# A change to a kernel

A Trainium2 kernel in raw Bass. Each change is traced through the code before it is run; then its result is given, and at the end why.

## The inputs

The reference program's inputs, by name, type and shape:

~~~text
L0_attn_x: float32 [8, 512, 128]
L0_attn_wq: float32 [128, 128]
L0_attn_wk: float32 [128, 128]
L0_attn_wv: float32 [128, 128]
L0_attn_wo: float32 [128, 128]
L0_ffn_Wg: float32 [8, 128]
L0_ffn_W1: float32 [8, 352, 128]
L0_ffn_W2: float32 [8, 128, 352]
L0_ffn_W3: float32 [8, 352, 128]
L1_attn_Wq: float32 [128, 128]
L1_attn_Wk: float32 [128, 128]
L1_attn_Wv: float32 [128, 128]
L1_attn_lambda_params: float32 [4]
L1_attn_g1: float32 [128]
L1_attn_g2: float32 [8]
L1_attn_g3: float32 [128]
L1_attn_W1: float32 [128, 128]
L1_attn_W2: float32 [128, 128]
L1_ffn_router_w: float32 [160, 128]
L1_ffn_expert_bias: float32 [160]
L1_ffn_w_gate: float32 [160, 64, 128]
L1_ffn_w_down: float32 [160, 128, 64]
L1_ffn_w_gate_shared: float32 [64, 128]
L1_ffn_w_down_shared: float32 [128, 64]
~~~

## The kernel

This version passes the check below. Parts that the changes do not touch are left out, as marked.

~~~python
import concourse.bass as bass
from concourse import mybir
from contextlib import ExitStack
import numpy as np
F32 = mybir.dt.float32
BF16 = mybir.dt.bfloat16
I32, U32 = mybir.dt.int32, mybir.dt.uint32
ALU = mybir.AluOpType
ACT = mybir.ActivationFunctionType
AX = mybir.AxisListType
P = 128
D = 128
NB = 8
L = 512
T = L // P
H = 16
HD = D // H
HA = HD + 1
E0, HID0 = 8, 352
U0 = E0 * HID0 // P
E1, INTER = 160, 64
TOPK1 = 8
LAG = 2
RH = 3
TILES = E1 + NB * L * TOPK1 // P
Q = 4
GROUPS = 2 * -(-TILES // (2 * Q * NB))
NG = GROUPS * NB
NJ = NG * Q
# ... lines 30 to 35 left out
PER_BATCH = dict(
# ... lines 37 to 40 left out
    gT0_ready=1, pT0_ready=1, p0_ps=1, x1_ready=1, xn1_ready=1, xn1T_ps=1, xn1T_ready=1, lg1_ps=1,
    lg1a_ready=1, lg1b_ready=1, probs_ready=1, chosen_ready=1, rank_ps=1, ranka_read=1, rankb_read=1, run_ready=1,
    places_ready=1, idx_ready=1,
    g_ps=U0, up_ps=U0, b_ps=U0, silu_ready=U0, hu_ready=U0, hw_ready=U0, down_done=U0 - 1, acc_done=1,
# ... lines 45 to 60 stand in the diff
        self.readers = {}
    def value(self, name, count):
        if self.reg is None:
            return count
        return (self.reg - self.first) * self.sems[name][1] + count
    def next(self, name, by=1):
        self.count[name] += by
        for names in self.readers.values():
            if name in names:
                names.remove(name)
        return self.sems[name][0], self.value(name, self.count[name])
    def lag(self, name, by):
        c = self.count[name] + 1 - by
        return None if c <= 0 and self.reg is None else (self.sems[name][0], self.value(name, c))
    def bank(self, bank):
        return [self.next(n) for n in list(self.readers.pop(bank, []))]
    def loop(self, reg, first):
        self.reg, self.first, self.entry = reg, first, dict(self.count)
    def loop_end(self, trips):
        for n, (_, per) in self.sems.items():
            got = self.count[n] - self.entry[n]
            assert got in (0, per), f"{n}: {got} events in the loop's body, {per} declared"
            self.count[n] += got * (trips - 1)
        self.reg = None
# ... lines 85 to 90 left out
    for at, name in ((0, "qkv0"), (1, "rope"), (3, "qk_T"), (4, "qkT_copy"), (6, "scores_a"), (7, "mask_a"),
                     (9, "scores_b"), (10, "mask_b"), (11, "av"), (12, "o_norm"), (14, "o_T"), (14, "oT_copy")):
        STEPS.setdefault(31 + 13 * t + at, []).append((name, t))
RES = {"res_silu", "res_gate", "res_T", "res_add", "res_norm", "res_r1", "xn1_T", "xn1T_copy", "router1", "probs1",
       "topk1a", "topk1b", "rank", "place_a", "place_b", "place_c", "scatter"}
STEPS1 = {0: [("a1_T", T - 1), "a1T_copy"], 1: ["ffh1", "gelu1", "xg"], 2: ["ffo1", "s1"], 3: ["shared_up"],
          4: ["shared_down"]}
for t in range(T):
    if t:
        STEPS1.setdefault(3 * t + 1, []).append(("mix1c", t - 1))
        STEPS1.setdefault(3 * t + 2, []).append(("a1_T", t - 1))
    for at, name in ((1, "qkv1"), (1, "elu1"), (2, "mix1a"), (3, "mix1b")):
# ... lines 103 to 112 stand in the diff
    with ctx:
        def sb(name, shape, dt=F32):
            return ctx.enter_context(nc.sbuf_tensor(name, shape, dt))
        def dram(name, shape, dt=F32):
            return nc.dram_tensor(name, shape, dt, kind="Internal").ap()
        w1_0, w3_0 = sb("w1_0", [P, U0 * P]), sb("w3_0", [P, U0 * P])
        w2_0 = sb("w2_0", [P, U0, D])
        wg_1 = sb("wg_1", [P, E1 * INTER])
# ... lines 121 to 126 left out
        before, onesb = sb("before", [P, P], BF16), sb("onesb", [P, P], BF16)
# ... lines 128 to 131 left out
        neg_half, pause, ppause = sb("neg_half", [P, H]), sb("pause", [P, 1]), sb("ppause", [P, 1])
        xs, xn0, xn0Tn, xn0T = sb("xs", [P, T, D]), sb("xn0", [P, T, D]), sb("xn0Tn", [P, L]), sb("xn0T", [P, L])
# ... lines 134 to 139 left out
        qkT, qm, att = sb("qkT", [P, 2 * P]), sb("qm", [P, 4, P]), sb("att", [P, 4, 4 * P])
# ... lines 141 to 143 left out
        sT0n, sT0, gT, pT = sb("sT0n", [P, L]), sb("sT0", [P, L]), sb("gT", [P, L]), sb("pT", [P, L])
        hs, hw = sb("hs", [P, 2, L]), sb("hw", [P, RH, L])
        xr, x1n, xn1, xn1Tn = sb("xr", [P, T, D]), sb("x1n", [P, T, D]), sb("xn1", [P, T, D]), sb("xn1Tn", [P, L])
        ms1, r1, r1all, s8, s8all = sb("ms1", [P, T]), sb("r1", [P, T]), sb("r1all", [P, NB, T]), sb("s8", [P, T]), sb("s8all", [P, NB, T])
        pp = sb("pp", [P, 2, T, E1])
        place, pr = pp[:, 0, :, :], pp[:, 1, :, :]
        m8, p8 = sb("m8", [P, T, 8]), sb("p8", [P, T, 8])
        idxy = sb("idxy", [P, NB + 1, T * 8], U32)
        idx = sb("idx", [P, T * 8], U32)
        pr2 = attf[:, 0:T * E1].rearrange("p (t e) -> p t e", t=T)
        chosen = attf[:, T * E1:T * E1 * 3 // 2].bitcast(BF16).rearrange("p (t e) -> p t e", t=T)
        run, runn = sb("run", [P, E1]), sb("runn", [P, E1])
        pages, pagesn, new = sb("pages", [P, E1]), sb("pagesn", [P, E1]), sb("new", [P, E1])
        pagesi, ones1 = sb("pagesi", [P, E1], I32), sb("ones1", [P, E1])
        given = sb("given", [P, E1])
        shift, shiftn, dshift = sb("shift", [P, E1]), sb("shiftn", [P, E1]), sb("dshift", [P, E1])
# ... lines 160 to 167 stand in the diff
        mn1, mxq1, ex1, qk1, v1, qc1 = rA, rB, rr, qk, sb("v1", [P, D]), sb("qc1", [P, D])
        prodA = attf[:, 0:HD * D].rearrange("p (e d h) -> p e d h", e=HD, d=HD)
# ... lines 170 to 183 stand in the diff
        x1_d, s1_d, sh_d = dram("x1_d", (NB, P, T, D)), dram("s1_d", (NB, P, T, D)), dram("sh_d", (NB, P, T, D))
        xn1T_d, pp_d = dram("xn1T_d", (NB, P, L)), dram("pp_d", (NB, P, 2, T, E1))
        ps = {n: ctx.enter_context(nc.psum_tensor(n, [P, 512], F32)) for n in ("G0", "G1", "B", "V", "ACC", "U", "X0", "X1")}
        G, B, V = [ps["G0"], ps["G1"]], ps["B"], ps["V"]
        ACC, U, X0, X1 = ps["ACC"], ps["U"], ps["X0"], ps["X1"]
        sems = {n: (ctx.enter_context(nc.semaphore(n)), LINKS.get(n, per)) for n, per in PER_BATCH.items()}
        sem = {n: s for n, (s, _) in sems.items()}
        loaded = {n: ctx.enter_context(nc.semaphore(f"{n}_loaded")) for n in ("small", "f0", "w1", "zeros", "tab")}
        once = {n: ctx.enter_context(nc.semaphore(n)) for n in ("const_ready", "zero_ready", "coef_in", "coef_exp", "half_in", "half_ps",
# ... lines 193 to 198 left out
        out_v = out.rearrange("(b t p) d -> b p t d", b=NB, p=P)
        block = ctx.enter_context(nc.Block())
        def layer0(seen, fori, f0):
            f0(-1, False, {"pre"})
            f0(0, True, {"pre"})
            f0(1, True, {"res", "pre"})
            f0(2, True, {"res", "pre"})
            with fori(3, NB - 1) as g:
                seen.loop(g, 3)
                f0(g, True, {"res", "pre"})
# ... lines 209 to 222 stand in the diff
        def settled(eng, seen, name, by=1):
            if seen.count[name]:
                eng.wait_ge(sem[name], seen.value(name, seen.count[name]))
            seen.next(name, by)
        @block.sync
        def _(sp):
            seen = Seen(sems)
            def load(dst, src, name):
                sp.dma_start(dst, src).then_inc(sem[name], 16)
            load(xs[:], x_v[0], "x_loaded")
            load(xr[:], x_v[0], "xr_loaded")
            for t, n in small:
                sp.dma_start(t[:], a[n]).then_inc(loaded["small"], 16)
# ... lines 236 to 243 stand in the diff
                if "res" in want:
                    sp.wait_ge(*seen.next("x1_ready"))
                    load(x1_d[b - 1], x1n[:], "x1_stored")
                    if not (isinstance(b, int) and b >= NB):
                        load(xr[:], x_v[b], "xr_loaded")
                if "pre" in want:
                    sp.wait_ge(*seen.next("xn0_ready"))
                    if more_x:
                        load(xs[:], x_v[b + 2], "x_loaded")
                if "res" in want:
                    sp.wait_ge(*seen.next("xn1T_ready"))
                    load(xn1T_d[b - 1], xn1Tn[:], "xn1T_stored")
                    sp.wait_ge(*seen.next("places_ready"))
# ... lines 257 to 261 left out
            with sp.Fori(3, NB - 2) as g:
                seen.loop(g, 3)
                f0(g, True, {"res", "pre"})
                seen.loop_end(NB - 5)
            f0(NB - 2, True, {"res", "pre"}, more_x=False)
            f0(NB - 1, True, {"res"})
            f0(NB, False, {"res"})
# ... lines 269 to 278 stand in the diff
            rows_v = rows.rearrange("(g q p) d -> g p q d", q=Q, p=P)
            def load_rows(n, par):
                done(sp, "xt_ps", n - 2)
                load(xg[:, par, :, :], rows_v[n], f"rows{par}_loaded")
            y_v = y_d.rearrange("(g q p) d -> g p q d", q=Q, p=P)
            def store_y(n, par):
# ... lines 285 to 291 stand in the diff
                        settled(sp, seen, "xg_ready")
                        settled(sp, seen, "sg_ps")
                        load(xin[:], xn1T_d[b], "xin_loaded")
                    load_rows(n, u % 2)
                    if not (isinstance(b, int) and n < LAGY):
                        store_y(n - LAGY, (u - LAGY) % 2)
# ... lines 298 to 322 stand in the diff
            def reuse(bank):
                for s, v in seen.bank(bank):
                    pe.wait_ge(s, v)
            def transposes(bank, src, name):
                for t in range(T):
                    last = nc.tensor.transpose(ps[bank][:, t * P:(t + 1) * P], src(t), ident[:])
                last.then_inc(sem[name], 1)
# ... lines 330 to 334 left out
            def s_router0(t):
                pe.wait_ge(*seen.next("xn0T_ready"))
                reuse("X1")
                for t in range(T):
                    last = nc.tensor.matmul(X1[:, t * E0:(t + 1) * E0], xn0Tn[:, t * P:(t + 1) * P], wr0[:], start=True, stop=True)
                last.then_inc(sem["lg0_ps"], 1)
                seen.readers["X1"] = ["e0_in"]
            def s_cw0_T(t):
# ... lines 343 to 345 left out
                for t in range(T):
                    last = nc.tensor.transpose(xb[0:3 * E0, t * P:(t + 1) * P],
                                               cwp0[:, t, :, :].rearrange("p a e -> p (a e)"), identb[:])
                last.then_inc(sem["cw0T_ps"], 1)
# ... lines 350 to 384 left out
            def s_av(t):
# ... lines 386 to 390 left out
                for h in range(H):
                    last = nc.tensor.matmul(V[:, h * HA:(h + 1) * HA], att[:, h // 4, (h % 4) * P:(h % 4 + 1) * P], vaug[:, h, :],
# ... lines 393 to 415 left out
            def s_router1(t):
# ... lines 417 to 419 left out
                for t in range(T):
                    bank = (X0, V)[t // 2]
                    last = nc.tensor.matmul(bank[:, (t % 2) * E1:(t % 2 + 1) * E1], xn1Tn[:, t * P:(t + 1) * P], wr1[:],
# ... lines 423 to 425 left out
            def s_rank(t):
# ... lines 427 to 434 left out
                for t in range(T):
                    last = nc.tensor.matmul(V[:, 0:E1], onesb[:], chosen[:, t, :], start=(t == 0), stop=(t == T - 1))
# ... lines 437 to 455 left out
            def s_shared_down(t):
                pe.wait_ge(*seen.next("sg_ready"))
                reuse("X1")
                for t in range(T):
                    last = nc.tensor.matmul(X1[:, t * P:(t + 1) * P], sg[0:INTER, t * P:(t + 1) * P], wds[:], start=True, stop=True)
                last.then_inc(sem["sh_ps"], 1)
# ... lines 462 to 467 left out
            def s_ffo1(t):
                pe.wait_ge(*seen.next("gl_ready"))
                reuse("X0")
                for t in range(T):
                    last = nc.tensor.matmul(X0[:, t * P:(t + 1) * P], gl[:, t * P:(t + 1) * P], wf2[:], start=True, stop=True)
                last.then_inc(sem["o1_ps"], 1)
                seen.readers["X0"] = ["s1_ready"]
            steps = {n[2:]: f for n, f in locals().items() if n.startswith("s_")}
            def others(table, u, want):
                for name, t in beside(table, u, want):
                    if name in steps:
                        steps[name](t)
            def f0(b, units, want):
                if isinstance(b, int) and b == 0:
                    pe.wait_ge(loaded["f0"], 48)
                if units:
                    pe.wait_ge(*seen.next("rot_ready"))
                for s in range(4 * (U0 + LAG)):
                    u, part = divmod(s, 4)
                    if units and u < U0 and part == 0:
# ... lines 488 to 490 left out
                        nc.tensor.matmul(G[u % 2][:, :], w1_0[:, u * P:(u + 1) * P], xn0T[:], start=True, stop=True).then_inc(sem["g_ps"], 1)
                        seen.next("g_ps")
                    if units and u < U0 and part == 1:
# ... lines 494 to 496 left out
                        nc.tensor.matmul(U[:, :], w3_0[:, u * P:(u + 1) * P], xn0T[:], start=True, stop=True).then_inc(sem["up_ps"], 1)
# ... lines 498 to 514 left out
            pe.wait_ge(loaded["small"], 16 * len(small))
            pe.wait_ge(once["const_ready"], 1)
            layer0(seen, pe.Fori, f0)
            pe.wait_ge(once["half_in"], 1)
            for bank in ("X0", "X1", "V"):
                reuse(bank)
            for k in range(JB):
                last = nc.tensor.matmul(X0[:, k * P:(k + 1) * P], parj[:, k:k + 1].broadcast_to([P, P]), ident[:], start=True, stop=True)
# ... lines 523 to 533 stand in the diff
                def has(k):
                    return k in stages and not (isinstance(b, int) and b == 0 and u < k)
                if has(0):
                    pe.wait_ge(sem[f"rows{u % 2}_loaded"], (b * (GROUPS // 2) + u // 2 + 1) * 16)
                    done(pe, "xt_ready", n - 1)
                    for q in range(Q):
                        last = nc.tensor.transpose(G[0][:, q * P:(q + 1) * P], xg[:, u % 2, q, :], ident[:])
                    last.then_inc(sem["xt_ps"], 1)
                if has(1):
                    done(pe, "xt_ready", n - 1)
                    done(pe, "gt_ready", n - 2)
                    at = columns(0, n - 1, (E1 - 1) * INTER)
                    for q in range(Q):
                        last = nc.tensor.matmul(B[:, q * INTER:(q + 1) * INTER], xgTt[:, q * P:(q + 1) * P],
                                                wg_1[:, bass.ds(at[q], INTER)], start=True, stop=True)
                    last.then_inc(sem["gt_ps"], 1)
                if has(2):
                    done(pe, "gt_ready", n - 2)
                    done(pe, "ht_ready", n - 3)
                    for q in range(Q):
                        last = nc.tensor.transpose(V[:, q * P:(q + 1) * P], h1d[:, q, :, :].rearrange("p a i -> p (a i)"), ident[:])
                    last.then_inc(sem["ht_ps"], 1)
                if has(3):
                    done(pe, "ht_ready", n - 3)
                    done(pe, "y_ready", n - 4)
                    at = columns(1, n - 3, (E1 // 2 - 1) * D)
                    for q in range(Q):
# ... lines 561 to 575 stand in the diff
            def copy(dst, src, after, name):
                if after:
                    act.wait_ge(*seen.next(after))
                nc.scalar.activation(dst, src, ACT.Copy).then_inc(sem[name], 1)
            def s_xn0T_copy(t):
                settled(act, seen, "rot_ready")
# ... lines 582 to 598 left out
            def s_res_silu(t):
                act.wait_ge(*seen.next("acc_done"))
                nc.scalar.activation(gT[:], ACC[:, :], ACT.Silu).then_inc(sem["gT0_ready"], 1)
# ... lines 602 to 604 left out
            def s_probs1(t):
                act.wait_ge(*seen.next("lg1a_ready"))
                act.wait_ge(*seen.next("lg1b_ready"))
                nc.scalar.activation(pr, place, ACT.Sigmoid).then_inc(sem["probs_ready"], 1)
# ... lines 609 to 613 left out
            def s_shared_up(t):
                act.wait_ge(*seen.next("sg_ps"))
                nc.scalar.activation(sg[0:INTER, :], U[0:INTER, :], ACT.Silu).then_inc(sem["sg_ready"], 1)
            def s_shared_down(t):
                act.wait_ge(*seen.next("sh_ps"))
                settled(act, seen, "sh_stored", 16)
                nc.scalar.activation(shb[:], X1[:, :].rearrange("p (t d) -> p t d", t=T), ACT.Copy).then_inc(sem["sh_ready"], 1)
# ... lines 621 to 626 stand in the diff
            steps = {n[2:]: f for n, f in locals().items() if n.startswith("s_")}
            def others(table, u, want):
                for name, t in beside(table, u, want):
                    if name in steps:
                        steps[name](t)
            def f0(b, units, want):
                for s in range(4 * U0):
                    u, part = divmod(s, 4)
                    if units and part == (1 if s > 4 else 1):
# ... lines 636 to 638 left out
                        nc.scalar.activation(hs[:, u % 2, :], G[u % 2][:, :], ACT.Silu).then_inc(sem["silu_ready"], 1)
# ... lines 640 to 642 left out
            act.wait_ge(once["coef_in"], 2)
            nc.scalar.activation(lw[:, 2:4], lw[:, 0:2], ACT.Exp).then_inc(once["coef_exp"], 1)
            layer0(seen, act.Fori, f0)
            def group(n, b, u, stages):
# ... lines 647 to 652 left out
                if has(1):
                    done(act, "gt_ps", n - 1)
                    done(act, "ht_ps", n - 2)
                    nc.scalar.activation(h1d[:], B[:, 0:Q * INTER].rearrange("p (q i) -> p q i", q=Q).unsqueeze(2)
                                         .broadcast_to([P, Q, 2, INTER]), ACT.Silu).then_inc(sem["gt_ready"], 1)
                if has(3):
                    done(act, "y_ps", n - 3)
                    par = (u - 3) % 2 if u < 10 ** 6 else (n - 3) % 2
                    if not (isinstance(b, int) and b == 0 and u < 5):
# ... lines 662 to 681 stand in the diff
            def rsqrt(v, name="rsq"):
                pool.wait_ge(*seen.next(name + "_in"))
                nc.gpsimd.tensor_tensor(v, v, neg_half[:, 0:v.shape[1]], ALU.pow).then_inc(sem[name + "_ready"], 1)
            def waited(name):
                if seen.count[name]:
                    pool.wait_ge(sem[name], seen.value(name, seen.count[name]))
                seen.next(name)
                nc.gpsimd.tensor_tensor(ppause[:], neg_half[:, 0:1], neg_half[:, 0:1], ALU.mult).then_inc(sem[name], 1)
# ... lines 690 to 695 left out
            def s_scatter(t):
                pool.wait_ge(*seen.next("idx_ready"))
                waited("pool_link")
                for t in range(T):
# ... lines 700 to 711 stand in the diff
                            steps[name](t)
            nc.gpsimd.memset(x1n[:], 0.0).then_inc(once["zero_ready"], 1)
            nc.gpsimd.memset(neg_half[:], -0.5).then_inc(once["neg_ready"], 1)
# ... lines 715 to 740 stand in the diff
            LK = ["dve_link"]
            def link(ins):
                seen.next(LK[0])
# ... lines 744 to 750 stand in the diff
            def ask(ins, name="rsq"):
                ins.then_inc(sem[name + "_in"], 1)
                seen.next(name + "_in")
# ... lines 754 to 763 left out
            def norm_take(src, dst, name):
                take()
                for t in range(T):
                    last = nc.vector.tensor_scalar(dst[:, t, :], src[:, t, :], mv[:, t, 0:1], rs[:, t:t + 1], ALU.subtract, ALU.mult)
                last.then_inc(sem[name], 1)
# ... lines 769 to 781 left out
            def s_exp0(t):
# ... lines 783 to 786 left out
                nc.vector.tensor_tensor(l0[:], lgt, mx0[:].unsqueeze(2).broadcast_to([P, T, E0]), ALU.subtract).then_inc(sem["e0_in"], 1)
# ... lines 788 to 856 left out
            bres = [0]
# ... lines 858 to 925 left out
            def s_place_b(t):
# ... lines 927 to 934 left out
                for i, (bank, done_) in enumerate(((X0, "ranka_read"), (X1, "rankb_read"))):
                    nc.vector.tensor_tensor(place[:, 2 * i:2 * i + 2, :], bank[:, 0:2 * E1].rearrange("p (t e) -> p t e", t=2),
                                            base[:].unsqueeze(1).broadcast_to([P, 2, E1]), ALU.add).then_inc(sem[done_], 1)
# ... lines 938 to 945 left out
                nc.vector.tensor_tensor(place, place, chosen, ALU.mult).then_inc(sem["places_ready"], 1)
            def s_place_c(t):
# ... lines 948 to 954 left out
                nc.vector.tensor_scalar(idx[:], p8f, -1.0, None, ALU.add).then_inc(sem["idx_ready"], 1)
# ... lines 956 to 970 left out
            def s_mix1a(t):
                dve.wait_ge(*seen.next("mx1_ready"))
                dve.wait_ge(*seen.next("ex1_ready"))
                nc.vector.scalar_tensor_tensor(qk1[:], ex1[:], -1.0, mxq1[:], ALU.add, ALU.add).then_inc(sem["k1_ready"], 1)
# ... lines 975 to 995 left out
            def s_mix1b(t):
# ... lines 997 to 1001 left out
                link(nc.vector.scalar_tensor_tensor(sq1[:], a1[:], 1.0, a1[:], ALU.mult, ALU.mult, accum_out=rd1[:]))
                join()
                ask(nc.vector.tensor_scalar(rd1[:], rd1[:], 1.0 / D, RMS_EPS, ALU.mult, ALU.add), "rsq1")
            def s_mix1c(t):
                take("rsq1")
                sqf = sq1[:].rearrange("p h d -> p (h d)")
# ... lines 1008 to 1013 stand in the diff
                nc.vector.tensor_tensor(s1b[:], a1b[:], X0[:, :].rearrange("p (t d) -> p t d", t=T), ALU.add).then_inc(sem["s1_ready"], 1)
            steps = {n[2:]: f for n, f in locals().items() if n.startswith("s_")}
            def others(table, u, want):
                for name, t in beside(table, u, want):
                    if name in steps:
# ... lines 1019 to 1025 stand in the diff
                    dve.wait_ge(*seen.next("cw0T_ready"))
                    settled(dve, seen, "acc_done")
                    link(nc.vector.tensor_copy(cw0T[:], cw0Tn[:]))
                    nc.vector.tensor_copy(xn0T[:], xn0Tn[:]).then_inc(sem["rot_ready"], 1)
                for s in range(4 * U0):
                    u, part = divmod(s, 4)
                    if units and part == 2:
# ... lines 1033 to 1039 left out
                        nc.vector.tensor_tensor(hw[:, u % RH, :], hs[:, u % 2, :], B[:, :], ALU.mult).then_inc(sem["hw_ready"], 1)
                    if units and s == 4:
                        dve.wait_ge(*seen.next("sT0_ready"))
                        if "res" in want:
                            dve.wait_ge(sem["pT0_ready"], seen.value("pT0_ready", seen.count["pT0_ready"] + 1))
# ... lines 1045 to 1050 left out
            dve.wait_ge(loaded["small"], 16 * len(small))
# ... lines 1052 to 1055 left out
            nc.vector.memset(vaug[:], 1.0).then_inc(once["const_ready"], 1)
            lm = lam[:].rearrange("p (a b) -> p a b", b=2)
            nc.vector.tensor_tensor(lw[:, 0:2], lm[:, :, 0], lm[:, :, 1], ALU.mult).then_inc(once["coef_in"], 1)
            link(nc.vector.memset(coef[:], SCALE1))
            nc.vector.tensor_scalar(g2r[:], g2r[:], 1.0 - LAMBDA_INIT, None, ALU.mult).then_inc(once["coef_in"], 1)
            dve.wait_ge(once["coef_exp"], 1)
# ... lines 1062 to 1076 left out
            nc.vector.tensor_scalar(tabi[:, 1, :], hj[:], float(D), None, ALU.mult).then_inc(once["tab_ready"], 1)
            nc.vector.scalar_tensor_tensor(parj[:], hj[:], -2.0, ej[:], ALU.mult, ALU.add).then_inc(once["half_in"], 1)
            dve.wait_ge(once["half_ps"], 1)
            nc.vector.tensor_scalar(half_of, X0[:, :], hid[:, 0:1], None, ALU.is_equal).then_inc(once["half_ready"], 1)
            dve.wait_ge(once["half_ready"], 1)
            dve.wait_ge(sem["scattered"], 16 * T * TOPK1 * NB)
            dve.wait_ge(sem["x1_stored"], 16 * NB)
            dve.wait_ge(sem["xn1T_stored"], 16 * NB)
            dve.wait_ge(sem["pp_stored"], 16 * NB)
            nc.vector.memset(pause[:], 0.0).then_inc(once["phase2"], 1)
            LK[0] = "dve_link2"
            def group(n, b, u):
                if isinstance(b, int) and b == 0 and u < 2:
                    return
                done(dve, "ht_ps", n - 2)
                done(dve, "y_ps", n - 3)
# ... lines 1093 to 1143 stand in the diff
    from concourse import mybir as _mybir
    from concourse.bass_utils import run_bass_kernel_spmd as _run
    i = {k: _np.asarray(v) for k, v in inputs.items()}
    f4 = _np.float32
# ... lines 1148 to 1152 left out
    def rows(v):
# ... lines 1154 to 1168 left out
        "w2_0": tiles(i["L0_ffn_W2"].transpose(0, 2, 1).reshape(-1, D), U0),
# ... lines 1170 to 1205 left out
~~~

## The check

Each version is built for the chip and then run in the instruction-level simulator with its race detector on. The run must end, and the outputs must be finite and agree with the reference within bounds. A version can fail by a data race, a semaphore race, a deadlock, NaN or inf, wrong values, a read of memory that it has not written, or a refusal by the build. The simulator fills memory that was never written with NaN and refuses most reads of bytes that still belong to an earlier tile. The race detector takes semaphore waits and drains, with what follows from them, as order. Queue order serves between TensorE's matmuls and transposes, except in the row-tile case below; on another engine it does not order a compute instruction's write after an earlier compute instruction's read, whatever the distance. It also counts as data races, when nothing orders them, two engines on one PSUM bank and 32-partition quadrant, reads included; two matmuls from different row tiles of one tiling mode into one bank and quadrant; and two Pool instructions in which different Q7 cores both read or both write the same 16 partitions, the cores being counted from each operand's start partition. A wait on an engine's compute instruction covers its earlier compute instructions. Most reads of SBUF or PSUM bytes last written under another tensor's name are refused, padding included.

## Change 1, to the kernel above

~~~diff
--- before.py
+++ after.py
@@ -45,16 +45,16 @@
     xg_ready=1, qkv1_ps=T, mn1_ready=T, mx1_ready=T, ex1_ready=T, v1_ready=T, k1_ready=T, prod1_ready=T, a1_ready=T,
     a1T_ps=T, a1T_ready=1, h1_ps=1, gl_ready=1, o1_ps=1, s1_ready=1, sg_ps=1, sg_ready=1, sh_ps=1, sh_ready=1,
     xt_ps=GROUPS, xt_ready=GROUPS, gt_ps=GROUPS, gt_ready=GROUPS, ht_ps=GROUPS, ht_ready=GROUPS, y_ps=GROUPS, y_ready=GROUPS,
-    idxc_ready=1, w8_ready=1, sum_ready=1, g1_ready=1, out_ready=1, gathered_used=T,
+    idxc_ready=1, w8_ready=2 * T, sum_ready=2, g1_ready=2, out_ready=2, gathered_used=2 * T,
     rsq_in=3 + 0, rsq_ready=3 + 0, rsq1_in=2 * T, rsq1_ready=2 * T,
     x_loaded=16, xr_loaded=16, x1_stored=16, xn1T_stored=16, pp_stored=16, scattered=16 * T * TOPK1,
     xin_loaded=16, s1_stored=16, sh_stored=16, rows0_loaded=16 * GROUPS // 2,
     rows1_loaded=16 * GROUPS // 2, y_stored=16 * GROUPS,
-    ppf_loaded=16, x1f_loaded=16, s1f_loaded=16, shf_loaded=16, gath0=16 * TOPK1 * T // 2, gath1=16 * TOPK1 * T // 2,
-    out_stored=16,
-    dve_link=0, dve_link2=0, dve_link3=0, pool_link=1, pool_link3=T,
+    ppf_loaded=16 * 2 * T, x1f_loaded=32, s1f_loaded=32, shf_loaded=32, gath0=16 * TOPK1 * T, gath1=16 * TOPK1 * T,
+    out_stored=32,
+    dve_link=0, dve_link2=0, dve_link3=0, pool_link=1, pool_link3=2 * T,
 )
-LINKS = dict(dve_link=105, dve_link2=41, dve_link3=42)
+LINKS = dict(dve_link=105, dve_link2=41, dve_link3=124)
 class Seen:
     def __init__(self, sems):
         self.sems, self.count, self.reg, self.first = sems, {n: 0 for n in sems}, None, 0
@@ -103,10 +103,31 @@
         STEPS1.setdefault(3 * t + at, []).append((name, t))
 STEPS1[GROUPS - 1] = [("mix1c", T - 1)]
 LATE = {("a1_T", T - 1), ("a1T_copy", 0), ("ffh1", 0), ("gelu1", 0), ("ffo1", 0), ("s1", 0)}
+FIRST_END = NB // 2
+ENDS = {0: [("load_pp", 0), ("load_pp", 1), ("weigh", 7), ("load_s1", 1), ("end_sum", 1)], 1: [("load_pp", 2), ("end_out", 1), "idxc"],
+        2: [("load_pp", 3), ("store_out", 1)], 5: [("load_rest", 0), ("load_s1", 0)], 8: [], 9: [("end_out", 0)],
+        10: [("store_out", 0)], 12: [("load_rest", 1)]}
+for i, (at, used) in enumerate(((2, 4), (3, 5), (5, 7), (6, 8), (8, 10), (9, 11), (11, 13), (12, None))):
+    ENDS.setdefault(at, []).append(("gather", i))
+    if used:
+        ENDS.setdefault(used, []).append(("weigh", i))
+    if i < T:
+        ENDS.setdefault(used + 1, []).append(("load_pp", T + i))
+ENDS[8].append(("end_sum", 0))
+LATE_END = {("weigh", 7), ("load_s1", 1), ("end_sum", 1), ("end_out", 1), ("store_out", 1)}
+ENDING = {"load_pp", "load_rest", "load_s1", "gather", "weigh", "end_sum", "end_out", "store_out", "idxc"}
+for at, names in ENDS.items():
+    STEPS1.setdefault(at, []).extend(names)
+def kind(name, t):
+    if name in RES:
+        return "res"
+    if name in ENDING:
+        return "late_end" if (name, t) in LATE_END else "end"
+    return "late" if (name, t) in LATE else "pre"
 def beside(table, u, want):
     for s in table.get(u, []):
         name, t = s if isinstance(s, tuple) else (s, 0)
-        if ("res" if name in RES else "late" if (name, t) in LATE else "pre") in want:
+        if kind(name, t) in want:
             yield name, t
 def build(nc, a, out):
     ctx = ExitStack()
@@ -160,8 +181,9 @@
         limit, base, scr = sb("limit", [P, E1]), sb("base", [P, E1]), sb("scr", [P, E1])
         cj, ej, hj, parj = sb("cj", [P, JB]), sb("ej", [P, JB]), sb("hj", [P, JB]), sb("parj", [P, JB])
         hji, tabi = sb("hji", [P, JB], I32), sb("tabi", [P, 2, JB], I32)
+        w2f = w2_0[:].rearrange("p u d -> p (u d)")
         half_of = qm[:].rearrange("p a b -> p (a b)")
-        tabs = hw[0:1, 0:2, :].bitcast(I32)
+        tabs = [w2f[0:1, 2048:2560].bitcast(I32), w3_0[0:1, 2048:2560].bitcast(I32)]
         xin, xgT, r1c = sb("xin", [P, L]), xn0, sb("r1c", [P, T])
         xgT = xn0[:].rearrange("p t d -> p (t d)")
         coef, lw = sb("coef", [P, HD]), sb("lw", [P, 4])
@@ -170,14 +192,15 @@
         prodB = attf[:, HD * D:2 * HD * D].rearrange("p (h d e) -> p h d e", h=H, d=HD)
         kv1, at1, sq1, ss1, rd1, a1 = sb("kv1", [P, HD, HD]), sb("at1", [P, H, HD]), sb("sq1", [P, H, HD]), sb("ss1", [P, H]), sb("rd1", [P, 1]), sb("a1", [P, H, HD])
         a1b, a1T, gl, s1b, sg, shb = xn1, oT, sT0, x1n, pT, xr
-        idxc = idx
+        idxc, s8c = sb("idxc", [P, 2, T * 8], U32), sb("s8c", [P, 2, T])
         xg = w1_0[:, 0:2 * Q * D].rearrange("p (r q d) -> p r q d", r=2, q=Q)
         h1d = w1_0[:, 2 * Q * D:3 * Q * D].rearrange("p (q s i) -> p q s i", q=Q, s=2)
         xgTt, hT, ys = xn0T, xn0Tn, hs
-        y8 = att[:].rearrange("p g c -> p (g c)").rearrange("p (r k d) -> p r k d", r=2, k=8)
-        w8, acc, g1, outs = sb("w8", [P, T, 8]), xs, gT, xn1
-        terms = wg_1[:, 0:T * TOPK1 * E1].rearrange("p (k e) -> p k e", e=E1)
-        x1f, s1f, shf = w3_0[:, 0:T * D].rearrange("p (t d) -> p t d", t=T), x1n, xr
+        y8 = w2f[:, 0:2048].rearrange("p (r k d) -> p r k d", r=2, k=8)
+        terms = hw[:].rearrange("p a b -> p (a b)")[:, 0:TOPK1 * E1].rearrange("p (k e) -> p k e", e=E1)
+        w8, g1 = sb("w8", [P, T, 8]), w1_0[:, 2048:2560]
+        acc = w1_0[:, 1536:2048].rearrange("p (t d) -> p t d", t=T)
+        x1f, s1f, shf, outs = (w3_0[:, i * T * D:(i + 1) * T * D].rearrange("p (t d) -> p t d", t=T) for i in range(4))
         rows = dram("rows", (NJ * P, D))
         y_d = dram("y_rows", (NG * Q * P, D))
         tab_d = dram("tile_table", (2, JB * P), I32)
@@ -209,14 +232,19 @@
                 seen.loop_end(NB - 4)
             f0(NB - 1, True, {"res"})
             f0(NB, False, {"res"})
-        def per_batch(seen, fori, f, first=0):
-            f(0)
-            with fori(1, NB) as b:
+        def layer1_passes(seen, fori, f):
+            f(0, {"pre"})
+            with fori(1, FIRST_END) as b:
                 seen.loop(b, 1)
-                f(b)
-                seen.loop_end(NB - 1)
-        def now(b):
-            return {"pre"} if isinstance(b, int) and b == 0 else {"late", "pre"}
+                f(b, {"pre", "late"})
+                seen.loop_end(FIRST_END - 1)
+            f(FIRST_END, {"pre", "late", "end"})
+            with fori(FIRST_END + 1, NB) as b:
+                seen.loop(b, FIRST_END + 1)
+                f(b, {"pre", "late", "end", "late_end"})
+                seen.loop_end(NB - FIRST_END - 1)
+        def ended(b, half):
+            return (b - FIRST_END) * 2 + half
         def done(eng, name, n):
             if not (isinstance(n, int) and n < 0):
                 eng.wait_ge(sem[name], n + 1)
@@ -236,8 +264,9 @@
             for t, n in ((w1_0, "w1_0"), (w3_0, "w3_0"), (w2_0, "w2_0")):
                 sp.dma_start(t[:], a[n]).then_inc(loaded["f0"], 16)
             sp.wait_ge(once["zero_ready"], 1)
-            sp.dma_start(rows.rearrange("(p j r) d -> p j (r d)", p=P, r=T), x1n[:].rearrange("p t d -> p (t d)").unsqueeze(1).broadcast_to([P, NJ // T, L]))\
-                .then_inc(loaded["zeros"], 16)
+            for r_d in (rows, y_d):
+                sp.dma_start(r_d.rearrange("(p j r) d -> p j (r d)", p=P, r=T), x1n[:].rearrange("p t d -> p (t d)").unsqueeze(1).broadcast_to([P, NJ // T, L]))\
+                    .then_inc(loaded["zeros"], 16)
             for t, n in ((wg_1, "wg_1"), (wd_1, "wd_1"), (wgs, "wgs"), (wds, "wds")):
                 sp.dma_start(t[:], a[n]).then_inc(loaded["w1"], 16)
             def f0(b, units, want, more_x=True):
@@ -269,10 +298,11 @@
             sp.wait_ge(once["tab_ready"], 1)
             sp.dma_start(tab_d.rearrange("f (k p) -> p f k", p=P), tabi[:], allow_slow_non_contiguous=True).then_inc(once["tab_out"], 16)
             sp.wait_ge(once["tab_out"], 16)
-            sp.dma_start(tabs, tab_d.rearrange("f (o j) -> o f j", o=1)).then_inc(loaded["tab"], 16)
-            sp.wait_ge(loaded["tab"], 16)
+            for f in range(2):
+                sp.dma_start(tabs[f], tab_d[f:f + 1, :]).then_inc(loaded["tab"], 16)
+            sp.wait_ge(loaded["tab"], 32)
             sp.wait_ge(sem["scattered"], 16 * T * TOPK1 * NB)
-            sp.wait_ge(loaded["zeros"], 16)
+            sp.wait_ge(loaded["zeros"], 32)
             sp.wait_ge(sem["x1_stored"], 16 * NB)
             sp.wait_ge(sem["xn1T_stored"], 16 * NB)
             sp.wait_ge(sem["pp_stored"], 16 * NB)
@@ -285,7 +315,26 @@
                 done(sp, "y_ready", n)
                 sp.dma_start(y_v[n], ys[:, par, :].rearrange("p (q d) -> p q d", q=Q)).then_inc(once[f"yst{par}"], 16)
             LAGY = 5
-            def layer1(b):
+            def s_load_pp(i, b):
+                if seen.count["ppf_loaded"] >= 16 * T:
+                    sp.wait_ge(*seen.next("w8_ready"))
+                seen.next("ppf_loaded", 16)
+                load(pp[:, :, i % T, :], pp_d[ended(b, i // T)][:, :, i % T, :], "ppf_loaded")
+            def s_load_rest(half, b):
+                load(x1f, x1_d[ended(b, half)], "x1f_loaded")
+                load(shf, sh_d[ended(b, half)], "shf_loaded")
+            def s_load_s1(half, b):
+                sp.wait_ge(sem["s1_stored"], (ended(b, half) + 1) * 16)
+                load(s1f, s1_d[ended(b, half)], "s1f_loaded")
+            def s_store_out(half, b):
+                sp.wait_ge(*seen.next("out_ready"))
+                load(out_v[ended(b, half)], outs, "out_stored")
+            steps = {n[2:]: f for n, f in locals().items() if n.startswith("s_")}
+            def ends(b, u, want):
+                for name, i in beside(STEPS1, u, want):
+                    if name in steps:
+                        steps[name](i, b - 1 if (name, i) in LATE_END else b)
+            def layer1(b, want):
                 for u in range(GROUPS):
                     n = b * GROUPS + u
                     if u == 0:
@@ -298,25 +347,21 @@
                     if u == 6:
                         sp.wait_ge(*seen.next("sh_ready"))
                         load(sh_d[b], shb[:], "sh_stored")
-                    if u == 4 and "late" in now(b):
+                    if u == 4 and "late" in want:
                         sp.wait_ge(*seen.next("s1_ready"))
                         load(s1_d[b - 1], s1b[:], "s1_stored")
-            per_batch(seen, sp.Fori, layer1)
+                    ends(b, u, want)
+            layer1_passes(seen, sp.Fori, layer1)
             for n in range(NG - LAGY, NG):
                 store_y(n, n % 2)
             sp.wait_ge(*seen.next("s1_ready"))
             load(s1_d[NB - 1], s1b[:], "s1_stored")
-            sp.wait_ge(sem["s1_stored"], 16 * NB)
+            for u in range(GROUPS):
+                ends(NB, u, {"late_end"})
+            sp.wait_ge(sem["out_stored"], 16 * NB)
             sp.wait_ge(sem["sh_stored"], 16 * NB)
-            def end(b):
-                load(pp[:], pp_d[b], "ppf_loaded")
-                load(x1f[:], x1_d[b], "x1f_loaded")
-                load(s1f[:], s1_d[b], "s1f_loaded")
-                load(shf[:], sh_d[b], "shf_loaded")
-                sp.wait_ge(*seen.next("out_ready"))
-                load(out_v[b], outs[:], "out_stored")
-            per_batch(seen, sp.Fori, end)
-            sp.wait_ge(sem["out_stored"], 16 * NB)
+            for par in range(2):
+                sp.wait_ge(once[f"yst{par}"], 16 * NG // 2)
         @block.tensor
         def _(pe):
             seen = Seen(sems)
@@ -523,11 +568,11 @@
             last.then_inc(once["half_ps"], 1)
             pe.wait_ge(once["half_ready"], 1)
             pe.wait_ge(loaded["w1"], 64)
-            pe.wait_ge(loaded["tab"], 16)
+            pe.wait_ge(loaded["tab"], 32)
             pe.wait_ge(once["phase2"], 1)
             def columns(field, n, high):
                 _, at = nc.values_load_multi_w_load_instructions(
-                    tabs[0:1, field, bass.ds(n * Q, Q)], engines=[mybir.EngineType.PE], min_val=0, max_val=high,
+                    tabs[field][:, bass.ds(n * Q, Q)], engines=[mybir.EngineType.PE], min_val=0, max_val=high,
                     skip_runtime_bounds_check_because="the table's experts are held below E1")
                 return at
             def group(n, b, u, stages):
@@ -561,15 +606,16 @@
                         last = nc.tensor.matmul(ACC[:, q * P:(q + 1) * P], hT[:, q * P:(q + 1) * P],
                                                 wd_1[:, bass.ds(at[q], D)], start=True, stop=True)
                     last.then_inc(sem["y_ps"], 1)
-            def layer1(b):
+            def layer1(b, want):
                 for u in range(GROUPS):
                     group(b * GROUPS + u, b, u, {0, 1, 2, 3})
-                    others(STEPS1, u, now(b))
-            per_batch(seen, pe.Fori, layer1)
+                    others(STEPS1, u, want)
+            layer1_passes(seen, pe.Fori, layer1)
             for k in range(1, 4):
                 group(NG - 1 + k, NB, 10 ** 6, set(range(k, 4)))
-            for u in range(GROUPS):
-                others(STEPS1, u, {"late"})
+            for last in ({"late"}, {"late_end"}):
+                for u in range(GROUPS):
+                    others(STEPS1, u, last)
         @block.scalar
         def _(act):
             seen = Seen(sems)
@@ -621,6 +667,9 @@
             def s_a1T_copy(t):
                 act.wait_ge(*seen.next("a1T_ps", T))
                 nc.scalar.activation(a1T[:], X1[:, :], ACT.Copy).then_inc(sem["a1T_ready"], 1)
+            def s_end_sum(half):
+                act.wait_ge(*seen.next("sum_ready"))
+                nc.scalar.activation(g1, acc.rearrange("p t d -> p (t d)"), ACT.Silu).then_inc(sem["g1_ready"], 1)
             def s_gelu1(t):
                 act.wait_ge(*seen.next("h1_ps"))
                 nc.scalar.activation(gl[:], U[:, :], ACT.Gelu).then_inc(sem["gl_ready"], 1)
@@ -662,20 +711,17 @@
                         k = (b * (GROUPS // 2) + (u - 3) // 2) if u < 10 ** 6 else (n - 3) // 2
                         act.wait_ge(once[f"yst{par}"], k * 16)
                     nc.scalar.activation(ys[:, par, :], ACC[:, :], ACT.Copy).then_inc(sem["y_ready"], 1)
-            def layer1(b):
+            def layer1(b, want):
                 for u in range(GROUPS):
                     group(b * GROUPS + u, b, u, {0, 1, 3})
-                    others(STEPS1, u, now(b))
+                    others(STEPS1, u, want)
             act.wait_ge(once["phase2"], 1)
-            per_batch(seen, act.Fori, layer1)
+            layer1_passes(seen, act.Fori, layer1)
             for k in range(1, 4):
                 group(NG - 1 + k, NB, 10 ** 6, {1, 3} if k == 1 else {3})
-            for u in range(GROUPS):
-                others(STEPS1, u, {"late"})
-            def end(b):
-                act.wait_ge(*seen.next("sum_ready"))
-                nc.scalar.activation(g1[:], acc[:].rearrange("p t d -> p (t d)"), ACT.Silu).then_inc(sem["g1_ready"], 1)
-            per_batch(seen, act.Fori, end)
+            for last in ({"late"}, {"late_end"}):
+                for u in range(GROUPS):
+                    others(STEPS1, u, last)
         @block.gpsimd
         def _(pool):
             seen = Seen(sems)
@@ -700,12 +746,30 @@
                     for k in range(TOPK1):
                         pool.indirect_dma_start(rows, bass.IndirectOffsetOnAxis(ap=idx[:, t * 8 + k:t * 8 + k + 1], axis=0), xn1[:, t, :], None)\
                             .then_inc(sem["scattered"], 16)
+            step_of = [0]
+            def s_gather(i):
+                if i == 0:
+                    pool.wait_ge(*seen.next("idxc_ready"))
+                if i % T == 0:
+                    groups = (E1 + L * TOPK1 // P) // Q + ended(step_of[0], i // T) * (L * TOPK1 // P // Q)
+                    for par in range(2):
+                        pool.wait_ge(once[f"yst{par}"], groups * 8)
+                c = seen.count["gathered_used"] - 1
+                if c > 0 or seen.reg is not None:
+                    pool.wait_ge(sem["gathered_used"], seen.value("gathered_used", c))
+                seen.next("gathered_used")
+                waited("pool_link3")
+                t = i % T
+                for k in range(TOPK1):
+                    pool.indirect_dma_start(y8[:, i % 2, k, :], None, y_d, bass.IndirectOffsetOnAxis(
+                        ap=idxc[:, i // T, t * 8 + k:t * 8 + k + 1], axis=0)).then_inc(sem[f"gath{i % 2}"], 16)
             def s_mix1a(t):
                 rsqrt(ss1[:], "rsq1")
             def s_mix1b(t):
                 rsqrt(rd1[:], "rsq1")
             steps = {n[2:]: f for n, f in locals().items() if n.startswith("s_")}
-            def others(n, table, want):
+            def others(n, table, want, b=0):
+                step_of[0] = b
                 for u in range(n):
                     for name, t in beside(table, u, want):
                         if name in steps:
@@ -715,26 +779,11 @@
             pool.wait_ge(once["neg_ready"], 1)
             def f0(b, units, want):
                 if isinstance(b, int) and b == 1:
-                    pool.wait_ge(loaded["zeros"], 16)
+                    pool.wait_ge(loaded["zeros"], 32)
                 others(4 * U0, STEPS, want)
             layer0(seen, pool.Fori, f0)
             pool.wait_ge(once["phase2"], 1)
-            per_batch(seen, pool.Fori, lambda b: others(GROUPS, STEPS1, now(b)))
-            for par in range(2):
-                pool.wait_ge(once[f"yst{par}"], 16 * NG // 2)
-            def end(b):
-                for t in range(T):
-                    if t == 0:
-                        pool.wait_ge(*seen.next("idxc_ready"))
-                    c = seen.count["gathered_used"] - 1
-                    if c > 0 or seen.reg is not None:
-                        pool.wait_ge(sem["gathered_used"], seen.value("gathered_used", c))
-                    seen.next("gathered_used")
-                    waited("pool_link3")
-                    for k in range(TOPK1):
-                        pool.indirect_dma_start(y8[:, t % 2, k, :], None, y_d, bass.IndirectOffsetOnAxis(ap=idxc[:, t * 8 + k:t * 8 + k + 1], axis=0))\
-                            .then_inc(sem[f"gath{t % 2}"], 16)
-            per_batch(seen, pool.Fori, end)
+            layer1_passes(seen, pool.Fori, lambda b, want: others(GROUPS, STEPS1, want, b))
         @block.vector
         def _(dve):
             seen = Seen(sems)
@@ -744,7 +793,8 @@
                 ins.then_inc(sem[LK[0]], 1)
                 return ins
             def join():
-                dve.wait_ge(sem[LK[0]], seen.value(LK[0], seen.count[LK[0]]))
+                if seen.count[LK[0]]:
+                    dve.wait_ge(sem[LK[0]], seen.value(LK[0], seen.count[LK[0]]))
             def join_alone():
                 join()
                 nc.vector.memset(pause[:], 0.0)
@@ -1008,6 +1058,40 @@
                 link(nc.vector.tensor_scalar(sqf, g3r[:], rd1[:, 0:1], 1.0, ALU.mult, ALU.add))
                 join()
                 nc.vector.tensor_tensor(a1b[:, t, :], a1[:].rearrange("p h d -> p (h d)"), sqf, ALU.mult).then_inc(sem["a1_ready"], 1)
+            def s_idxc(t):
+                link(nc.vector.tensor_copy(s8c[:], s8all[:, bass.ds(ended(bres[0], 0), 2), :]))
+                nc.vector.tensor_copy(idxc[:], idxy[:, bass.ds(ended(bres[0], 0), 2), :]).then_inc(sem["idxc_ready"], 1)
+            def s_weigh(i):
+                t = i % T
+                dve.wait_ge(*seen.next("ppf_loaded", 16))
+                nc.vector.memset(pause[:], 0.0)
+                link(nc.vector.max(p8[:, t, :], place[:, t, :]))
+                join()
+                for k in range(TOPK1):
+                    link(nc.vector.scalar_tensor_tensor(terms[:, k, :], place[:, t, :], p8[:, t, k:k + 1], pr[:, t, :], ALU.is_equal, ALU.mult,
+                                                        accum_out=w8[:, t, k:k + 1]))
+                join()
+                nc.vector.tensor_scalar(w8[:, t, :], w8[:, t, :], s8c[:, i // T, t:t + 1], None, ALU.mult).then_inc(sem["w8_ready"], 1)
+                dve.wait_ge(*seen.next("w8_ready"))
+                dve.wait_ge(*seen.next(f"gath{i % 2}", 16 * TOPK1))
+                y = y8[:, i % 2, :, :]
+                link(nc.vector.tensor_tensor(y, y, w8[:, t, :].unsqueeze(2).broadcast_to([P, 8, D]), ALU.mult))
+                join()
+                nc.vector.tensor_reduce(acc[:, t, :], y.rearrange("p k d -> p d k"), AX.X, ALU.add).then_inc(sem["gathered_used"], 1)
+            def s_end_sum(half):
+                settled_all("gathered_used")
+                dve.wait_ge(*seen.next("shf_loaded", 16))
+                nc.vector.tensor_tensor(acc, acc, shf, ALU.add).then_inc(sem["sum_ready"], 1)
+            def s_end_out(half):
+                dve.wait_ge(*seen.next("g1_ready"))
+                dve.wait_ge(*seen.next("s1f_loaded", 16))
+                link(nc.vector.tensor_tensor(s1f, s1f, g1.rearrange("p (t d) -> p t d", t=T), ALU.mult))
+                join()
+                dve.wait_ge(*seen.next("x1f_loaded", 16))
+                settled(dve, seen, "out_stored", 16)
+                nc.vector.tensor_tensor(outs, x1f, s1f, ALU.add).then_inc(sem["out_ready"], 1)
+            def settled_all(name):
+                dve.wait_ge(*seen.next(name, T))
             def s_s1(t):
                 dve.wait_ge(*seen.next("o1_ps"))
                 settled(dve, seen, "s1_stored", 16)
@@ -1019,7 +1103,7 @@
                         steps[name](t)
             def f0(b, units, want):
                 if isinstance(b, int) and b == 1:
-                    dve.wait_ge(loaded["zeros"], 16)
+                    dve.wait_ge(loaded["zeros"], 32)
                 bres[0] = b - 1
                 if units:
                     dve.wait_ge(*seen.next("xn0T_ready"))
@@ -1093,51 +1177,20 @@
                 nc.vector.tensor_tensor(hT[:].rearrange("p (q r) -> p q r", q=Q), V[:, :].rearrange("p (q r) -> p q r", q=Q),
                                         half_of[:, bass.ds((n - 2) * Q, Q)].unsqueeze(2).broadcast_to([P, Q, P]), ALU.mult)\
                     .then_inc(sem["ht_ready"], 1)
-            def layer1(b):
+            def layer1(b, want):
+                if isinstance(b, int) and b == FIRST_END:
+                    join()
+                    LK[0] = "dve_link3"
                 bres[0] = b
                 for u in range(GROUPS):
                     group(b * GROUPS + u, b, u)
-                    others(STEPS1, u, now(b))
-            per_batch(seen, dve.Fori, layer1)
+                    others(STEPS1, u, want)
+            layer1_passes(seen, dve.Fori, layer1)
             for k in range(1, 3):
                 group(NG - 1 + k, NB, 10 ** 6)
-            for u in range(GROUPS):
-                others(STEPS1, u, {"late"})
-            LK[0] = "dve_link3"
-            nc.vector.tensor_copy(idxc[:], idxy[:, 0, :]).then_inc(sem["idxc_ready"], 1)
-            def end(b):
-                dve.wait_ge(*seen.next("ppf_loaded", 16))
-                nc.vector.memset(pause[:], 0.0)
-                for t in range(T):
-                    link(nc.vector.max(p8[:, t, :], place[:, t, :]))
-                join()
-                for t in range(T):
-                    for k in range(TOPK1):
-                        link(nc.vector.scalar_tensor_tensor(terms[:, t * TOPK1 + k, :], place[:, t, :], p8[:, t, k:k + 1], pr[:, t, :], ALU.is_equal, ALU.mult,
-                                                            accum_out=w8[:, t, k:k + 1]))
-                join()
-                link(nc.vector.tensor_tensor(w8[:], w8[:], s8all[:, b, :].unsqueeze(2).broadcast_to([P, T, 8]), ALU.mult))
-                join()
-                for t in range(T):
-                    dve.wait_ge(*seen.next(f"gath{t % 2}", 16 * TOPK1))
-                    if t == T - 1:
-                        dve.wait_ge(sem["gath0"], seen.value("gath0", seen.count["gath0"]))
-                        nc.vector.tensor_copy(idxc[:], idxy[:, b + 1, :]).then_inc(sem["idxc_ready"], 1)
-                    y = y8[:, t % 2, :, :]
-                    link(nc.vector.tensor_tensor(y, y, w8[:, t, :].unsqueeze(2).broadcast_to([P, 8, D]), ALU.mult))
-                    join()
-                    nc.vector.tensor_reduce(acc[:, t, :], y.rearrange("p k d -> p d k"), AX.X, ALU.add).then_inc(sem["gathered_used"], 1)
-                    dve.wait_ge(*seen.next("gathered_used"))
-                dve.wait_ge(*seen.next("shf_loaded", 16))
-                nc.vector.tensor_tensor(acc[:], acc[:], shf[:], ALU.add).then_inc(sem["sum_ready"], 1)
-                dve.wait_ge(*seen.next("g1_ready"))
-                dve.wait_ge(*seen.next("s1f_loaded", 16))
-                link(nc.vector.tensor_tensor(s1f[:], s1f[:], g1[:].rearrange("p (t d) -> p t d", t=T), ALU.mult))
-                join()
-                dve.wait_ge(*seen.next("x1f_loaded", 16))
-                settled(dve, seen, "out_stored", 16)
-                nc.vector.tensor_tensor(outs[:], x1f[:], s1f[:], ALU.add).then_inc(sem["out_ready"], 1)
-            per_batch(seen, dve.Fori, end)
+            for last in ({"late"}, {"late_end"}):
+                for u in range(GROUPS):
+                    others(STEPS1, u, last)
 def kernel(**inputs):
     import numpy as _np
     import concourse.bacc as _bacc
~~~

### Trace

1. The diff, hunk by hunk.
- Counts: `w8_ready=2*T`, `sum_ready`, `g1_ready`, `out_ready` at 2, `gathered_used=2*T`, `ppf_loaded=16*2*T`, 32 per pass for the three other end loads, 512 for each of `gath0`/`gath1`, `dve_link3=124`.
- `ENDS`, `LATE_END`, `kind` spread the end work over layer 1 passes 4 to 7, two batches a pass, with a tail in the next pass.
- Buffers: `tabs` in `w2_0`/`w3_0`, `y8` in `w2_0`, `acc`/`g1` in `w1_0`, `terms` in `hw`, `x1f,s1f,shf,outs` in `w3_0`; new `idxc`, `s8c`.
- `layer1_passes`, `ended` replace `per_batch`, `now`.
- SP: `y_d` zeroed, two tab loads, steps `load_pp`, `load_rest`, `load_s1`, `store_out`.
- PE: tab index and wait at 32. ACT: `s_end_sum`. Pool: `s_gather`. DVE: guarded `join`, `s_idxc`, `s_weigh`, `s_end_sum`, `s_end_out`, link switch at pass 4.

2. Constants: U0=22, TILES=416, GROUPS=14, NG=112, FIRST_END=4. `w1_0`, `w2_0`, `w3_0` each have 2816 columns. In `w1_0`: xg 0:1024, h1d 1024:1536, acc 1536:2048, g1 2048:2560. In `w2_0`: y8 0:2048, a table row at 2048:2560. In `w3_0`: four 512-column tiles, then the other table row. `terms` takes 1280 of 1536 columns of `hw`. Nothing overlaps, and growth is small.

3. Does 124 hold? The passing layer 1 pass has 41 links. Added are one in `s_idxc`, ten in each of eight `s_weigh` (one max, eight terms, one product) and one in each of two `s_end_out`: 41+1+80+2=124. In passes 5 to 7 DVE counts 8 `w8_ready`, 512 on each gath and 2*T `gathered_used`. SP counts 8 `w8_ready`, since the count of `ppf_loaded` is already 128 there. The assertions close.

4. Can the gather stall the ring of engines? It waits `once[f"yst{par}"]` at `groups*8`, groups = 48+8*ended. Pass 4, u=2 needs 48 stored groups, and SP has issued through n=53. Pass 7, i=4 at u=8 needs 104 groups, and SP issues n=103 at u=10. Pool holds `mix1b(2)` behind this gather, and DVE needs that rsqrt in `mix1c(2)` at u=10. SP's store of 103 needs `y_ready` from ACT's u=8 group and `xt_ps` of u=8. SP's `load_pp(7)` at u=9 needs only weigh 3 of u=8. Neither depends on DVE at u=10, so it moves on.

5. Slots of `y8`: gather i waits for i-1 uses, so weigh i-2 has ended. Gather 4 (u=8) needs weigh 2 (u=7), and gather 0 of the next pass needs weigh 6 (u=13). Two gathers of one parity are never in flight together, so each gath wait, a full 128 beyond the last, is unambiguous.

6. `idxc`/`s8c` are rewritten at u=1. Weigh 7 at u=0 has waited for the last gather and for its own `w8_ready`, which follows the read of `s8c`. `acc` is rewritten by weigh 4 at u=10, after `end_out(0)` waited `g1_ready`. `outs` is guarded by `settled(... "out_stored", 16)`. These close.

7. The pp loads. SP runs `load_pp(0)` and `load_pp(1)` at u=0, `load_pp(2)` at u=1, `load_pp(3)` at u=2 of pass 4. For these four, `seen.count["ppf_loaded"] >= 16 * T` is false (0, 16, 32, 48), so no wait stands before them. All four do `then_inc(sem["ppf_loaded"], 16)`. DVE's weigh 0 at u=4 does `dve.wait_ge(*seen.next("ppf_loaded", 16))`, a wait at 16. Is load 1's increment held back until that wait is met? SP waits on `w8_ready` for the first time only at `load_pp(4)`, u=5, and never on `ppf_loaded`. So loads 0 to 3 can be in flight together.

8. Can one queue serve as the order? The Trainium skill (DMA page, on why a DMA increments by 16) states that two DMAs in flight on one semaphore can meet the earlier wait with the later one's engine completions, and that completion is not FIFO per issuing engine. Taken alone, the wait at 16 could be met by load 1's increments or by a mixture, while `pp[:, :, 0, :]` is still landing. Weigh 1 waits at 32 with loads 2 and 3 issued too, and taken alone the same follows. Elsewhere the code keeps one transfer per semaphore in flight or waits for the full total (`rows0`/`rows1`, `yst0`/`yst1`, tab at 32). Taken alone, this is a wait that different increments can meet.

9. Do later passes repeat it? In pass 5, `load_pp(0)` and `load_pp(1)` wait only for weighs 4 and 5, and both go out at u=0. Weigh 7 of the previous batch waits at 128 on DVE at u=0. SP reaches these loads after `w8_ready` 5 and 6, with no wait on `ppf_loaded` itself. Taken alone, the wait at 128 raises the same question.

10. DRAM read-backs. `s_load_s1` waits `s1_stored`, with `ended+1` stores: pass 7, half 0 needs 7, and the seventh was issued at u=4, so it closes. `s_load_rest` has no wait on `sh_stored`. Pass 7, half 1 reads `sh_d[7]` at u=12, and the store of `sh_d[7]` was issued at u=6 of the same pass. ACT's `settled(act, seen, "sh_stored", 16)` for that store has no later shared_down. The final SP wait on `sh_stored` comes after the loop. No wait on `sh_stored` orders the write of `sh_d[7]` before the read. Half 0 of pass 7 reads `sh_d[6]` at u=5, before SP's `sh_ready` wait at u=6, and SP has no wait on `sh_stored` before it either. This may be a DRAM data race, met in pass 7.

11. Gathers read chosen rows of `y_d` while `store_y` writes later groups. The rows differ as long as pages are handed out batch by batch. The `y_d` zeroing is complete by `loaded["zeros"]` at 32. Whether the detector counts the whole tensor is not decided by printed lines.

12. Weighing. Two suspicions stand: the shared `ppf_loaded` semaphore, met in pass 4 at the first weigh, and the missing `sh_stored` wait, met in pass 7. The first is met earlier and is the form in which different increments satisfy one wait, so a semaphore race is the forecast. A data race is the next possibility, through the pp bytes or `sh_d`.

Verdict before the run: it fails with a semaphore race (chance of passing: 7 in 100).

### Result

The version passed the check.

## Why change 1 passed

A near version deadlocked:

~~~text
DeadlockException: Deadlock detected!
simulate(): machine quiescent with 6 timeline(s) still parked — deadlock:
  Core 0: SP waits for DVE, DVE waits for SP.
  The program has branches, so an instruction said to be still to come may never run.
  Core 0: SP is stuck at I-821 (DMACopy, kernel.py:259): s1_ready (Sem168) is 7 and must be >= 8. DVE I-14356 (TensorTensor, kernel.py:1096) would add 1, but comes 4 instructions after I-14349, where DVE is stuck.
  Core 0: DVE is stuck at I-14349 (TensorTensor, kernel.py:1086): s1f_loaded (Sem205) is 112 and must be >= 128. SP I-823 (DMACopy, kernel.py:259) would add 16, but comes 1 instruction after I-821, where SP is stuck.
[cut]
~~~

From that version to this one:

~~~diff
--- before.py
+++ after.py
@@ -614,6 +614,7 @@
             for k in range(1, 4):
                 group(NG - 1 + k, NB, 10 ** 6, set(range(k, 4)))
-            for u in range(GROUPS):
-                others(STEPS1, u, {"late", "late_end"})
+            for last in ({"late"}, {"late_end"}):
+                for u in range(GROUPS):
+                    others(STEPS1, u, last)
         @block.scalar
         def _(act):
@@ -719,6 +720,7 @@
             for k in range(1, 4):
                 group(NG - 1 + k, NB, 10 ** 6, {1, 3} if k == 1 else {3})
-            for u in range(GROUPS):
-                others(STEPS1, u, {"late", "late_end"})
+            for last in ({"late"}, {"late_end"}):
+                for u in range(GROUPS):
+                    others(STEPS1, u, last)
         @block.gpsimd
         def _(pool):
@@ -1187,6 +1189,7 @@
             for k in range(1, 3):
                 group(NG - 1 + k, NB, 10 ** 6)
-            for u in range(GROUPS):
-                others(STEPS1, u, {"late", "late_end"})
+            for last in ({"late"}, {"late_end"}):
+                for u in range(GROUPS):
+                    others(STEPS1, u, last)
 def kernel(**inputs):
     import numpy as _np
~~~

The easiest place to break was the tail. Batch 7 ends there: `load_s1` with `b - 1` = 7 reads `s1_d[7]`, and SP first does `sp.wait_ge(*seen.next("s1_ready"))`, stores batch 7 and only then runs its late_end steps. DVE must therefore finish `s1` before `end_out(1)`. In `STEPS1` the late `s1` is at u=2, but `end_out(1)` is at u=1.

`for last in ({"late"}, {"late_end"}):` runs every late step first. The near version merged the sets. Its message shows SP at `s1_ready` 7, needing 8, and DVE at `s1f_loaded` 112, needing 128, with DVE's increment of `s1_ready` four instructions further on.

ACT needs the split as well. Merged, its `end_sum(1)` at u=0 waits `sum_ready` ahead of `gelu1`, on which `s1` depends through `ffo1`. PE has no late_end step, so its split is inert. Passes 5 to 7 are safe: their delayed half reads batch 1, 3 or 5, stored earlier.

The deciding rule, that each engine takes its waits in program order so the producer must precede the wait closing the cycle, comes from the code and the message.

The trace in hindsight. No step walked the tail; step 3 stopped at counts for the passes. The printed `for last in ({"late"}, {"late_end"}):`, beside SP's `s1_ready` wait and `load_s1`, would have shown the real risk and its closure.

Steps 7 to 9 took the shared count for the checker's verdict without tracing DVE's `ht_ps` wait in `group`, which stands behind PE's wait for a rows load that SP issued after these pp loads. Their counts hold: `ppf_loaded` can have several loads in flight. The Trainium skill says an earlier wait can then pass too soon; the run reported no semaphore race, and the output does not say why.

Step 10 also named something this version has. `s_load_rest` has no printed `sh_stored` wait, and in pass 7 it reads `sh_d[6]` at u=5 and `sh_d[7]` at u=12. The older code waited for all `sh_stored` before its end loads. The checker accepted it, but the Trainium skill asks for the first DMA's completion wait. Effects of both on a chip: not run. Step 12 ranked them without support from the checker's observed behaviour.

To carry over. When work is delayed by a pass in a software-pipelined kernel, order the drained tail by hand on every engine, checking that the last batch's producer steps precede the waits that consume its stored result. Keep a hazard named by a skill page apart from the forecast of what the simulator will report, until the waits that the engine has already passed are traced.
